# A change to a kernel

A Trainium2 kernel in raw Bass. Each change is traced through the code before it is run; then its result is given, and at the end why.

## The inputs

From the reference program:

~~~python
kernel_name = 'mk_xattn_ffn_d2_seqx_r8_b441b2'
~~~

The reference program's inputs, by name, type and shape:

~~~text
x: float32 [16, 64, 512]
ctx_4096: float32 [16, 64, 512]
pos_BxS2: int32 [16, 64]
mask_BxSxS2_ik0: int32 [16, 64, 64]
L0_xattn_Wq: float32 [512, 4096]
L0_xattn_Wk: float32 [512, 1024]
L0_xattn_Wv: float32 [512, 1024]
L0_xattn_Wo: float32 [4096, 512]
L0_ffn_w_gate: float32 [256, 512]
L0_ffn_s_wgate: float32 [256]
L0_ffn_w_up: float32 [256, 512]
L0_ffn_s_wup: float32 [256]
L0_ffn_w_down: float32 [512, 256]
L0_ffn_s_wdown: float32 [512]
L0_ffn_inv_gate: float32 [512]
L0_ffn_inv_up: float32 [512]
L0_ffn_inv_inter: float32 [256]
L1_xattn_Wq: float32 [1536, 512]
L1_xattn_Wk: float32 [384, 512]
L1_xattn_Wv: float32 [384, 512]
L1_xattn_Wo: float32 [512, 1536]
L1_ffn_gate: float32 [8, 16]
L1_ffn_kernel: float32 [512, 512]
L1_ffn_bias: float32 [512]
L1_ffn_lora_A: float32 [16, 32, 512]
L1_ffn_lora_B: float32 [16, 512, 32]
L1_ffn_lora_A_shared: float32 [32, 512]
L1_ffn_lora_B_shared: float32 [512, 32]
~~~

## The kernel

This version passes the check below. Parts that the changes do not touch are left out, as marked.

~~~python
from contextlib import ExitStack
import concourse.bass as bass
from concourse import mybir
P = 128
F32 = mybir.dt.float32
F32R = mybir.dt.float32r
BF16 = mybir.dt.bfloat16
I32 = mybir.dt.int32
U8 = mybir.dt.uint8
ALU = mybir.AluOpType
ACT = mybir.ActivationFunctionType
AX = mybir.AxisListType.X
B, S, E = 16, 64, 512
TOK = B * S
NT = TOK // P
KE = E // P
MAX_POS = 512
EPS = 1e-5
# ... lines 19 to 22 left out
NLORA, RANK = 16, 32
class Job:
    def __init__(self, kind, chunk, head, half, piece, slot):
        self.kind, self.chunk, self.head, self.half, self.piece, self.slot = kind, chunk, head, half, piece, slot
class Layer:
    def __init__(self, name, groups, dim, pieces, chunks, offsets, split_slots):
        self.name, self.groups, self.dim, self.pieces, self.chunks = name, groups, dim, pieces, chunks
        self.rope = self.full = dim == P
        self.scale = float(dim) ** -0.5
        self.no = 4 if self.full else 3
        self.nw = len(chunks)
        self.body_chunks = [("o", c) for c in range(self.no)] + [("w", c) for c in range(self.nw)]
        self.ring = len(self.body_chunks) // 2
        self.first_chunks = list(range(self.no, self.no + self.nw))
        self.split_slots = split_slots
        self.at = 1 if self.full else 4
        self.jobs = []
        for half in range(2):
            for i, c in enumerate(chunks):
                for piece in range(pieces if c in "KV" else 1):
                    self.jobs.append(Job(c[0], i, int(c[1]) if c[0] == "q" else 0, half, piece,
                                         (1 + 4 * half + offsets[i]) % 8))
        qk = v = done = 0
        for n, j in enumerate(self.jobs):
            j.n = n
            if j.kind == "V":
                j.own, v = v, v + 1
            else:
                j.own, qk = qk, qk + 1
                done += 2 if j.kind == "q" and not self.full else 1
                j.done = done
        self.nj, self.nqk, self.nv = len(self.jobs), done, v
    def cols(self, c):
        return P if self.chunks[c][0] == "q" else self.dim
    def in_slot(self, s):
# ... lines 58 to 64 stand in the diff
    if isinstance(value, int) and value <= 0:
        return
    eng.wait_ge(sem, value)
def build(nc, x, ctxT, pos, mask, w0, o0, wf, rows_f, w1, o1, gcol, eye32, kern, bias, la, lb, las, lbs, table, out):
    with ExitStack() as ctx:
        def sb(name, shape, dt=F32):
            return ctx.enter_context(nc.sbuf_tensor(name, shape, dt))
        def sem(name):
            return ctx.enter_context(nc.semaphore(name))
        hidh = sb("hidh", [P, KE, B, 2, S], F32R)
        hidl = sb("hidl", [P, KE, B, 2, S], F32R)
        xres = sb("xres", [P, NT, E])
        qt = sb("qt", [P, B, 4, S])
# ... lines 78 to 80 left out
        raw = sb("raw", [P, RING, 512])
# ... lines 82 to 87 left out
        pth = sb("pth", [P, 512], F32R)
        ptl = sb("ptl", [P, 512], F32R)
        ath = sb("ath", [P, 2, 4, P], F32R)
        atl = sb("atl", [P, 2, 4, P], F32R)
        vt = sb("vt", [P, 2, 512])
        qc = sb("qc", [P, 2, 512])
        qs = sb("qs", [P, 2, 512])
        sm = sb("sm", [P, 2, 512])
        hidden = sb("hidden", [P, B, S], U8)
        ident = sb("ident", [P, P])
        stats = sb("stats", [P, NT, 6])
        mv = sb("mv", [P, NT, 2])
        veps = sb("veps", [P, NT])
        rstd = sb("rstd", [P, NT])
# ... lines 102 to 116 left out
        ps_s = ctx.enter_context(nc.psum_tensor("ps_s", [P, 2, 4, P], F32))
        ps_t = ctx.enter_context(nc.psum_tensor("ps_t", [P, 512], F32))
        ps_a = ctx.enter_context(nc.psum_tensor("ps_a", [P, 512], F32))
        ps_y = ctx.enter_context(nc.psum_tensor("ps_y", [P, 512], F32))
        ps_p = ctx.enter_context(nc.psum_tensor("ps_p", [P, 2, 512], F32))
        ps_v = ctx.enter_context(nc.psum_tensor("ps_v", [P, 4, P], F32))
        names = ["x_loaded", "ctx_loaded", "pos_loaded", "mask_loaded", "table_loaded", "consts_loaded", "ffn_rows",
                 "ident_zero", "ident_ready", "consts_set", "places_made", "placef_ready", "pos_ok",
                 "hidden_ready", "table_hi", "table_lo", "onehot", "rope_ps", "rope_out",
                 "ctx_hi", "ctx_lo", "pad_zero", "out_stored0", "out_stored1"]
        s = {n: sem(n) for n in names}
        ln = {n: sem(f"ln_{n}") for n in ["stats", "aggr", "veps", "rstd", "normed", "xT_ready", "xT_hi", "xT_lo"]}
        XT = {0: 0, 2: NT, 3: 2 * NT}
        layer_sems = ["w_hi", "w_lo", "o_hi", "o_lo_pool", "o_lo_dve", "proj", "qk_ready", "vt_ready", "vT", "v_hi", "v_lo", "scores", "rowmax", "shifted", "exps", "rowsum", "rinv", "probs",
                      "probsT", "pT_hi", "pT_lo", "attnT", "at_hi", "at_lo", "y_ready", "y_added"]
        for L in (L0, L1):
            more = ["swapped", "cosined", "sined", "masked"] if L is L0 else []
            L.s = {n: sem(f"{L.name}_{n}") for n in layer_sems + more}
            L.loaded = [sem(f"{L.name}_loaded{r}") for r in range(L.ring)]
        f_names = ["w_hi", "w_lo", "xb", "xs", "amax", "scale", "rscale", "scaled", "q", "qT", "qT_ok", "gu",
# ... lines 137 to 144 left out
        w_names = {L0.name: w0, L1.name: w1}
        def w_view(t, L, c, k):
            return t[:, c, 0:KE * L.cols(c)].rearrange("p (k m) -> p k m", k=KE)[:, k, :]
# ... lines 148 to 151 left out
        def v_view(t, L):
            n = NT if L is L0 else B
            return t[:, 0:n * L.dim].rearrange("p (n d) -> p n d", n=n)
        def dest(L, j):
            if j.kind == "K":
                at = 512 * (j.half * L.pieces + j.piece)
                return kt[0:L.dim, at:at + 512].rearrange("p (b q) -> p b q", b=8)
            return qt[0:L.dim, 8 * j.half:8 * j.half + 8, j.head, :]
        def by_batch(ap):
            return ap.rearrange("p (b q) -> p b q", b=8)
        qt_flat = qt[:, :, :, :].rearrange("p b h q -> p (b h q)")
# ... lines 163 to 170 stand in the diff
        slots = qt_flat.rearrange("p (a n) -> p a n", n=512)
        inv_rows = cos[:, :].rearrange("p (m n) -> p m n", m=2)
        inv_inter = sin[:, 0:256]
# ... lines 174 to 178 left out
        iqTh = pth[:, 0:2 * 2 * P].rearrange("p (a k n) -> p a k n", a=2, k=2)
        flat_h, flat_l = (z[:, :, :, :, :].rearrange("p k b s q -> p (k b s q)") for z in (hidh, hidl))
        xf_h, xf_l = (z[:, 0:4096].rearrange("p (k n) -> p k n", k=KE) for z in (flat_h, flat_l))
        la_raw = [qc[:, 0, :], qc[:, 1, :], qs[:, 0, :], qs[:, 1, :]]
        lb_raw = [cos[:, 0:512], cos[:, 512:1024], sin[:, 0:512], sin[:, 512:1024]]
        las_raw = raw[:, 4, 0:KE * RANK]
        lbs_raw = vt[96:128, 1, :]
        bias_row = vt[:, 0, :]
# ... lines 187 to 190 left out
        be_h, be_l = wh, wl
        kn_h, kn_l = ([f[:, 7680:8192], w[:, 3, :], w[:, 4, :], f[:, 4096:4608]] for f, w in ((flat_h, wh), (flat_l, wl)))
        GROUPS = [(0, 3), (3, 6), (6, 8)]
# ... lines 194 to 214 stand in the diff
                        continue
                    if i >= L.ring:
                        pk, pc = L.body_chunks[i - L.ring]
                        before = (L.s["w_lo"], L.nw * (g + 1) + pc + 1) if pk == "w" else o_lo(L, g, pc)
# ... lines 219 to 242 stand in the diff
            for c in range(6):
                if c >= RING:
                    sp.wait_ge(f["w_lo"], c - RING + 1)
                sp.dma_start(raw[:, c % RING, :], wf[c]).then_inc(L0.loaded[c % RING], 16)
            sp.wait_ge(L0.s["cosined"], L0.nqk * L0.groups)
            sp.wait_ge(L0.s["sined"], L0.nqk * L0.groups)
            sp.wait_ge(L0.s["scores"], NT * L0.groups)
            for dst, at, n in [(inv_rows[:, 0, :], 0, 512), (inv_rows[:, 1, :], 512, 512), (inv_inter, 1024, 256),
# ... lines 251 to 256 stand in the diff
            sp.wait_ge(f["added"], NT)
            sp.wait_ge(ln["xT_ready"], XT[2] + NT)
            for dst, c in ((qc, 0), (qs, 2)):
                sp.dma_start(dst[:, :, :], la[:, c:c + 2, :]).then_inc(r["a_loaded"], 16)
            for dst, c in ((cos, 0), (sin, 2)):
                sp.dma_start(dst[:, :], lb[:, c * E:c * E + 2 * E]).then_inc(r["b_loaded"], 16)
            sp.wait_ge(f["w_lo"], 6)
            sp.dma_start(las_raw, las).then_inc(r["small_loaded"], 16)
            sp.wait_ge(L1.s["vT"], L1.nv * L1.groups)
            sp.dma_start(lbs_raw, lbs).then_inc(r["small_loaded"], 16)
            sp.dma_start(bias_row, bias.partition_broadcast(P)).then_inc(r["bias_loaded"], 16)
            for c in range(1, 3):
                sp.wait_ge(*o_lo(L1, L1.groups - 1, c))
            sp.dma_start(raw[:, 0:4, :], kern).then_inc(r["k_loaded"], 16)
            for t in range(NT):
                sp.wait_ge(r["final"], t + 1)
                sp.dma_start(out[t], qs[:, t % 2, :]).then_inc(s[f"out_stored{t % 2}"], 16)
            for i in range(2):
                sp.wait_ge(s[f"out_stored{i}"], 16 * (NT // 2))
        def product(pe, dst, ops, n, total, frees=None):
            for i, (a, b) in enumerate(ops):
                last = pe.matmul(dst, a, b, start=(n == 0 and i == 0), stop=(n == total - 1 and i == len(ops) - 1))
            return last
        def three(ah, al, bh, bl):
            return [(ah, bh), (ah, bl), (al, bh)]
        def pe_transpose_x(pe, p, t):
# ... lines 283 to 289 stand in the diff
            pg = g if j.n >= 2 else g - 1
            if prev.kind == "V":
                need(pe, L.s["vt_ready"], L.nv * pg + prev.own + 1)
            elif L.rope:
                need(pe, L.s["swapped"], 2 * (L.nqk * pg + prev.own + 1))
                need(pe, L.s["cosined"], L.nqk * pg + prev.own + 1)
            else:
                need(pe, L.s["qk_ready"], L.nqk * pg + prev.done)
            pe.wait_ge(L.s["w_lo"], L.nw * g + j.chunk + 1)
            for k in range(KE):
                if j.kind == "q" or L is L0:
                    src = 1 if j.kind == "q" else 0
                    rh, rl = (t[:, k, 8 * j.half:8 * j.half + 8, src, :] for t in (hidh, hidl))
                else:
                    b0 = 8 * j.half + 4 * j.piece
                    rh, rl = (t[:, k, b0:b0 + 4, :, :] for t in (hidh, hidl))
                ops = three(w_view(wh, L, j.chunk, k), w_view(wl, L, j.chunk, k), rh, rl)
                last = product(pe, ps_p[0:L.cols(j.chunk), j.n % 2, :], ops, k, KE)
            last.then_inc(L.s["proj"], 1)
# ... lines 309 to 369 left out
        def pe_slot(pe, L, g, t, first, last):
# ... lines 371 to 387 left out
            if t == 0 or not last:
                for j in L.in_slot(t):
                    pe_job(pe, L, g if t == 0 else g + 1, j)
# ... lines 391 to 394 left out
            elif not last:
                pe_probsT(pe, L, g + 1, 0)
            if last and t > 0:
# ... lines 398 to 404 stand in the diff
                    pe_job(pe, L, 0, j)
                if t == 4:
                    for j in L.vjobs(0)[1:]:
                        pe_vT(pe, L, 0, j)
        def pe_layer(pe, L, beside_last):
# ... lines 410 to 417 left out
            for t in range(NT):
                pe_slot(pe, L, L.groups - 1, t, False, True)
                beside_last(t)
# ... lines 421 to 428 stand in the diff
                    for k in range(4):
# ... lines 430 to 441 stand in the diff
                    pe.wait_ge(f["q"], 2 * t + m + 1)
                    need(pe, f["qT_ok"], 2 * t + m - 1)
                    for k in range(KE):
                        last = pe.transpose(ps_p[:, m, k * P:k * P + P], slots[:, 2 * m + t % 2, k * P:k * P + P], ident[:, :])
# ... lines 446 to 467 left out
            pe.wait_ge(f["w_lo"], 6)
# ... lines 469 to 496 left out
            def set_B(m):
                t0, t1 = GROUPS[m]
# ... lines 499 to 520 left out
            pe.wait_ge(L1.s["at_lo"], L1.at * NT * L1.groups)
            pe.wait_ge(L1.s["shifted"], NT * L1.groups)
            for m, (t0, t1) in enumerate(GROUPS):
                pe.wait_ge(ln["xT_lo"], XT[3] + t1)
# ... lines 525 to 543 left out
        def act_hi_x(act, p, t):
            act.wait_ge(ln["xT_ready"], XT[p] + t + 1)
            dst, src = x_dst(p, t, hidh, xf_h)
            act.activation(dst, src, ACT.Copy).then_inc(ln["xT_hi"], 1)
# ... lines 548 to 562 left out
        def act_first_splits(act, L, chunks):
            for c in chunks:
                i = L.first_chunks[c]
                act.wait_ge(L.loaded[i % L.ring], 16 * (1 if c < L.ring else 2))
                src, dst = split_ends(L, i, wh, oh)
                act.activation(dst, src, ACT.Copy).then_inc(L.s["w_hi"], 1)
        def act_splits(act, L, g, t, wanted):
            for i, (kind, c) in enumerate(L.body_chunks):
                if L.split_slots[i] != t or kind != wanted:
                    continue
                act.wait_ge(L.loaded[i % L.ring], 16 * chunk_count(L, g, i))
# ... lines 574 to 576 left out
        def act_job(act, L, g, j):
            act.wait_ge(L.s["proj"], L.nj * g + j.n + 1)
            src = ps_p[0:L.dim, j.n % 2, :]
            if j.kind == "V":
                n = L.nv * g + j.own
                need(act, L.s["vT"], n - 1)
                act.activation(vt[0:L.dim, j.own % 2, :], src, ACT.Copy).then_inc(L.s["vt_ready"], 1)
                return
            n = L.nqk * g + j.own
            if L.rope:
                need(act, L.s["qk_ready"], n - 1)
                for h in range(2):
                    act.activation(qs[64 * h:64 * h + 64, j.own % 2, :], ps_p[64 - 64 * h:128 - 64 * h, j.n % 2, :],
                                   ACT.Copy).then_inc(L.s["swapped"], 1)
            else:
                need(act, L.s["scores"], NT * (g - 1) + 4 if j.half == 0 else NT * g)
                act.activation(dest(L, j), by_batch(src), ACT.Copy).then_inc(L.s["qk_ready"], 1)
                if j.kind == "q":
                    act.activation(qt[32 * j.head:32 * j.head + 32, 8 * j.half:8 * j.half + 8, 3, :],
                                   by_batch(ps_p[96:128, j.n % 2, :]), ACT.Copy).then_inc(L.s["qk_ready"], 1)
# ... lines 597 to 603 left out
        def act_exp(act, L, g, t):
# ... lines 605 to 607 left out
            act.activation(sm[:, t % 2, 0:n], sm[:, t % 2, 0:n], ACT.Exp, scale=L.scale).then_inc(L.s["exps"], 1)
        def act_probsT(act, L, g, t):
# ... lines 610 to 616 left out
            else:
                act.activation(pth[:, :], ps_t[:, :], ACT.Copy).then_inc(L.s["pT_hi"], 1)
# ... lines 619 to 653 left out
        def act_first(act, L, slots_of):
            for t in slots_of:
                if t == 4:
                    act_v(act, L, 0, L.vjobs(0)[0])
                for j in L.in_slot(t):
                    act_job(act, L, 0, j)
                if t == 4:
                    for j in L.vjobs(0)[1:]:
                        act_v(act, L, 0, j)
# ... lines 663 to 671 left out
                act_slot(act, L, L.groups - 1, t, False, True)
                beside_last(t)
        @block.scalar
# ... lines 675 to 693 stand in the diff
                        act.wait_ge(L0.s["proj"], L0.nj * L0.groups)
                    act.wait_ge(L0.loaded[t % RING], 16 * (loads_before_ffn(t % RING) + t // RING + 1))
                    act.activation(wh[:, t, :], raw[:, t % RING, :], ACT.Copy).then_inc(f["w_hi"], 1)
# ... lines 697 to 722 left out
            def down_scaled(t):
                act.wait_ge(f["down"], t + 1)
                need(act, f["added"], t - 1)
                act.activation(qs[:, t % 2, :], ps_y[:, :], ACT.Copy, scale=qscale[:, t, 2:3]).then_inc(f["down_scaled"], 1)
# ... lines 727 to 750 left out
            def hi_A():
                act.wait_ge(L1.s["proj"], L1.nj * L1.groups)
# ... lines 753 to 759 left out
            def hi_kernel(chunks):
                act.wait_ge(r["k_loaded"], 16)
                for k in chunks:
                    act.activation(kn_h[k], raw[:, k, :], ACT.Copy).then_inc(r["k_hi"], 1)
# ... lines 764 to 806 left out
            for m, (t0, t1) in enumerate(GROUPS):
# ... lines 808 to 819 left out
                if m == 0:
                    for t in range(6, 8):
                        act_hi_x(act, 3, t)
        def sub_lo(eng, dst, src, hi):
            return eng.tensor_tensor(dst, src, hi.bitcast(F32), ALU.subtract)
        def dve_norm(dve, p, t):
            n = NT * p + t + 1
            dve.bn_stats(stats[:, t, :], xres[:, t, :]).then_inc(ln["stats"], 1)
            dve.wait_ge(ln["stats"], n)
# ... lines 829 to 849 stand in the diff
               .then_inc(L.s["cosined"], 1)
        def dve_rope(dve, L, g, j):
            n = L.nqk * g + j.own
            dve.wait_ge(L.s["sined"], n + 1)
            dve.wait_ge(L.s["cosined"], n + 1)
            need(dve, L.s["scores"], NT * (g - 1) + 4 if j.half == 0 else NT * g)
            dve.tensor_tensor(dest(L, j), by_batch(qc[:, j.own % 2, :]), by_batch(qs[:, j.own % 2, :]), ALU.add).then_inc(L.s["qk_ready"], 1)
        def dve_v(dve, L, g, j):
            dve.wait_ge(L.s["v_hi"], L.nv * g + j.own + 1)
            sub_lo(dve, v_dst(vl, L, j), ps_v[:, :, 0:L.dim], v_dst(vh, L, j)).then_inc(L.s["v_lo"], 1)
# ... lines 860 to 888 left out
        def dve_probsT(dve, L, g, t):
            u = NT * g + t
            if L is L0:
                for b in range(2):
                    dve.wait_ge(L.s["pT_hi"], 2 * u + b + 1)
                    rr, cc = slice(64 * b, 64 * b + 64), slice(256 * b, 256 * b + 256)
                    sub_lo(dve, ptl[rr, cc], ps_t[rr, 0:256], pth[rr, cc]).then_inc(L.s["pT_lo"], 1)
            else:
                dve.wait_ge(L.s["pT_hi"], u + 1)
                sub_lo(dve, ptl[:, :], ps_t[:, :], pth[:, :]).then_inc(L.s["pT_lo"], 1)
        def dve_attn(dve, L, g, t):
            u = NT * g + t
            dve.wait_ge(L.s["at_hi"], L.at * (u + 1))
            for (src, dst), (_, hi) in zip(attn_ends(L, t, atl), attn_ends(L, t, ath)):
                sub_lo(dve, dst, src, hi).then_inc(L.s["at_lo"], 1)
        def dve_splits(dve, L, g):
            for c in range(1, L.no, 2):
                dve.wait_ge(L.s["o_hi"], L.no * g + c + 1)
                src, dst = split_ends(L, c, wl, ol)
                sub_lo(dve, dst, src, oh[:, c, :]).then_inc(L.s["o_lo_dve"], 1)
        def dve_y(dve, L, g, t):
# ... lines 910 to 912 left out
            dve.tensor_tensor(xres[:, t, :], ps_y[:, :], xres[:, t, :], ALU.add).then_inc(L.s["y_added"], 1)
# ... lines 914 to 953 left out
        def dve_first(dve, L, slots_of):
            for t in slots_of:
                if t == 4:
                    dve_v(dve, L, 0, L.vjobs(0)[0])
                for j in L.in_slot(t):
                    if L.rope and j.kind != "V":
                        dve_cos(dve, L, 0, j)
                        if t < 7:
                            dve_rope(dve, L, 0, j)
                if t == 4:
                    for j in L.vjobs(0)[1:]:
                        dve_v(dve, L, 0, j)
        def dve_layer(dve, L, after_y, beside_last, ahead=lambda t: None):
# ... lines 967 to 982 left out
                ahead(t)
        @block.vector
        def _(dve):
# ... lines 986 to 993 stand in the diff
            dve.tensor_copy(posf, pos_raw).then_inc(s["pos_ok"], 1)
            dve.wait_ge(s["pos_ok"], 1)
            dve.tensor_scalar(wrap, posf, 0.0, float(MAX_POS), ALU.is_lt, ALU.mult).then_inc(s["pos_ok"], 1)
            dve.wait_ge(s["pos_ok"], 2)
            dve.tensor_tensor(posf, posf, wrap, ALU.add).then_inc(s["pos_ok"], 1)
            dve.wait_ge(s["pos_ok"], 3)
            dve.tensor_scalar(posf, posf, 0.0, float(MAX_POS - 1), ALU.max, ALU.min).then_inc(s["pos_ok"], 1)
            dve.wait_ge(s["pos_ok"], 4)
# ... lines 1002 to 1022 stand in the diff
            sub_lo(dve, gcl[:, :, :], gcols[:, :, :], gch[:, :, :]).then_inc(r["g_cols"], 1)
            def xb(t):
                return slots[:, 7, 256 * (t % 2):256 * (t % 2) + 256].bitcast(BF16)
            def normed(t):
                dve.wait_ge(ln["rstd"], NT + t + 1)
                need(dve, f["xs"], 2 * (t - 1))
                dve.tensor_scalar(xb(t), xres[:, t, :], mv[:, t, 0:1], rstd[:, t:t + 1], ALU.subtract, ALU.mult)\
                   .then_inc(f["xb"], 1)
            def after_l0(t):
                dve.wait_ge(L0.s["y_added"], NT * (L0.groups - 1) + t + 1)
                dve_norm(dve, 1, t)
# ... lines 1034 to 1054 left out
            def gate_up_scaled(t):
                dve.wait_ge(f["gu"], t + 1)
                for m, name in enumerate(("g", "u")):
                    dve.scalar_tensor_tensor(slots[:, 4, 256 * m:256 * m + 256], ps_a[:, INTER * m:INTER * m + INTER],
                                             qscale[:, t, m:m + 1], sgu_rows[m], ALU.mult, ALU.mult).then_inc(f[name], 1)
            def swiglu(t):
# ... lines 1061 to 1063 left out
                dve.tensor_tensor(slots[:, 5, 0:256], slots[:, 4, 0:256], slots[:, 5, 256:512], ALU.mult).then_inc(f["swiglu"], 1)
                dve.wait_ge(f["swiglu"], 3 * t + 2)
                dve.wait_ge(f["u"], t + 1)
                dve.tensor_tensor(slots[:, 5, 256:512], slots[:, 5, 0:256], slots[:, 4, 256:512], ALU.mult).then_inc(f["swiglu"], 1)
# ... lines 1068 to 1084 left out
            def added(t):
                dve.wait_ge(f["o"], t + 1)
                dve.tensor_tensor(xres[:, t, :], xres[:, t, :], qs[:, t % 2, :], ALU.add).then_inc(f["added"], 1)
            dve.wait_ge(s["ffn_rows"], 6 * 16)
# ... lines 1089 to 1112 left out
            def lo_set_A(pair):
                dve.wait_ge(r["ae_hi"], 3 * pair + 3)
                src = ps_v[:, :, :].rearrange("p a b -> p (a b)").rearrange("p (k n) -> p k n", k=2)
                for m, (t0, t1) in enumerate(GROUPS):
                    c = (slice(None), slice(2 * pair, 2 * pair + 2), m, slice(0, RANK * (t1 - t0)))
                    sub_lo(dve, ae_l[c], src[:, :, RANK * t0:RANK * t1], ae_h[c]).then_inc(r["ae_lo"], 1)
# ... lines 1119 to 1147 left out
            def after_l1(t):
                dve.wait_ge(L1.s["y_added"], NT * (L1.groups - 1) + t + 1)
# ... lines 1150 to 1157 left out
            for m, (t0, t1) in enumerate(GROUPS):
# ... lines 1159 to 1165 left out
                for i in range(n):
                    rr, cc = slice(RANK * i, RANK * i + RANK), slice(P * i, P * i + P)
                    sub_lo(dve, atl[rr, 0, i, :], ps_a[rr, cc], ath[rr, 0, i, :]).then_inc(r["ax_lo"], 1)
# ... lines 1169 to 1171 left out
                for t in range(t0, t1):
                    dve.wait_ge(r["y"], t + 1)
                    need(dve, s[f"out_stored{t % 2}"], 16 * (t // 2))
                    dve.tensor_tensor(qs[:, t % 2, :], y_bank(t), bias_row, ALU.add).then_inc(r["biased"], 1)
                    dve.wait_ge(r["biased"], t + 1)
                    dve.tensor_tensor(qs[:, t % 2, :], qs[:, t % 2, :], xres[:, t, :], ALU.add).then_inc(r["final"], 1)
                    if t < 2:
                        dve_lo_x(dve, 3, 6 + t)
        def pool_rstd(pool, p, t):
            pool.wait_ge(ln["veps"], NT * p + t + 1)
            pool.tensor_tensor(rstd[:, t:t + 1], veps[:, t:t + 1], mhalf[:, t:t + 1], ALU.pow).then_inc(ln["rstd"], 1)
        def pool_first_splits(pool, L, chunks):
            for c in chunks:
                i = L.first_chunks[c]
                pool.wait_ge(L.s["w_hi"], c + 1)
                src, dst = split_ends(L, i, wl, ol)
                sub_lo(pool, dst, src, split_ends(L, i, wh, oh)[1]).then_inc(L.s["w_lo"], 1)
        def pool_splits(pool, L, g, t, wanted):
            for i, (kind, c) in enumerate(L.body_chunks):
                if L.split_slots[i] != t or kind != wanted or (kind == "o" and c % 2):
                    continue
                if kind == "w":
                    pool.wait_ge(L.s["w_hi"], L.nw * (g + 1) + c + 1)
# ... lines 1195 to 1197 left out
                sub_lo(pool, dst, src, split_ends(L, i, wh, oh)[1])\
                    .then_inc(L.s["w_lo" if kind == "w" else "o_lo_pool"], 1)
        def pool_sin(pool, L, g, j):
            n = L.nqk * g + j.own
            pool.wait_ge(L.s["swapped"], 2 * (n + 1))
            pool.tensor_tensor(qs[:, j.own % 2, :], qs[:, j.own % 2, :], sin[:, 512 * j.half:512 * j.half + 512], ALU.mult)\
                .then_inc(L.s["sined"], 1)
        def pool_probs(pool, L, g, t):
# ... lines 1206 to 1209 left out
            pool.tensor_tensor(v, v, rinv[:, t % 2, :].unsqueeze(2).to_broadcast([P, 4, keys]), ALU.mult)\
                .then_inc(L.s["probs"], 1)
        def pool_slot(pool, L, g, t, first, last):
# ... lines 1213 to 1218 left out
            if L.rope and (t == 0 or not last):
                for j in L.in_slot(t):
                    if j.kind != "V":
                        pool_sin(pool, L, g if t == 0 else g + 1, j)
            if not last:
                pool_splits(pool, L, g, t, "w")
            elif t + 2 < NT:
# ... lines 1226 to 1232 stand in the diff
            pool_probs(pool, L, 0, 0)
            for t in range(NT):
                pool_slot(pool, L, 0, t, True, False)
# ... lines 1236 to 1242 left out
        def _(pool):
            pool.iota(places[:, :], [[P, 4]], base=0, channel_multiplier=1).then_inc(s["places_made"], 1)
            pool.memset(ident[:, :], 0.0).then_inc(s["ident_zero"], 1)
# ... lines 1246 to 1259 stand in the diff
                pool.wait_ge(f["xb"], t + 1)
                for m in range(2):
                    need(pool, f["qT"], 2 * (t - 2) + m + 1)
                    pool.tensor_tensor(slots[:, 2 * m + t % 2, :], xb(t), inv_rows[:, m, :], ALU.mult).then_inc(f["xs"], 1)
            def beside_l0(t):
                if t < 6:
                    pool.wait_ge(f["w_hi"], t + 1)
                    sub_lo(pool, wl[:, t, :], raw[:, t % RING, :], wh[:, t, :]).then_inc(f["w_lo"], 1)
                if t > 1:
                    pool_rstd(pool, 1, t - 2)
            pool_layer(pool, L0, beside_l0)
            pool.wait_ge(s["ffn_rows"], 6 * 16)
            smoothed(0)
            pool_rstd(pool, 1, NT - 2)
            pool_rstd(pool, 1, NT - 1)
            for i in range(NT + 3):
                if i + 1 < NT:
                    smoothed(i + 1)
                if 2 <= i <= NT + 1:
                    t = i - 2
                    pool.wait_ge(f["down_scaled"], t + 1)
                    pool.tensor_tensor(qs[:, t % 2, :], qs[:, t % 2, :], sdown_row, ALU.mult).then_inc(f["o"], 1)
                if i == NT:
                    pool_first_splits(pool, L1, range(0, 1))
                if 1 <= i <= NT:
# ... lines 1285 to 1287 left out
                    pool.tensor_tensor(slots[:, 6, INTER * (t % 2):INTER * (t % 2) + INTER], slots[:, 5, 0:128].bitcast(BF16),
                                       inv_inter, ALU.mult).then_inc(f["is"], 1)
# ... lines 1290 to 1295 left out
            def beside_l1(t):
                if t > 1:
                    pool_rstd(pool, 3, t - 2)
                for name, c in {1: ["a0", "a1", "a2"], 2: ["a3", "b0"], 3: ["b1", "b2"], 4: ["b3"], 6: ["k0", "k1"], 7: ["k2"]}.get(t, []):
                    srcs, his, los = operands[name]
                    pool.wait_ge(r[name + "_hi"], int(c) + 1)
                    sub_lo(pool, los[int(c)], srcs[int(c)], his[int(c)]).then_inc(r[name + "_lo"], 1)
# ... lines 1303 to 1312 left out
            for t in range(NT - 2, NT):
                pool_rstd(pool, 3, t)
            pool.wait_ge(r["k_hi"], KE)
            sub_lo(pool, kn_l[3], raw[:, 3, :], kn_h[3]).then_inc(r["k_lo"], 1)
def kernel(x, ctx_4096, pos_BxS2, mask_BxSxS2_ik0, L0_xattn_Wq, L0_xattn_Wk, L0_xattn_Wv, L0_xattn_Wo, L0_ffn_w_gate,
# ... lines 1318 to 1320 left out
    import numpy as np
    import concourse.bacc as bacc
    from concourse.bass_utils import run_bass_kernel_spmd
    a = np.asarray
    def tall(w):
        return a(w).reshape(-1, P, a(w).shape[1]).transpose(1, 0, 2)
    def group_weights(L, wq, wk, wv):
        q = tall(wq).reshape(P, KE, L.groups, 4, L.dim).transpose(2, 3, 0, 1, 4)
# ... lines 1329 to 1335 stand in the diff
            if name in "KV":
                w[:, c, :, :KE * L.dim] = (k if name == "K" else v).reshape(L.groups, P, -1)
            else:
                i = int(name[1])
                w[:, c] = np.concatenate([q[:, i], q[:, 3, :, :, 32 * i:32 * i + 32]], axis=-1).reshape(L.groups, P, -1)
        return w
    def thirds(wo):
        wo = wo.reshape(L1.groups, 4, L1.dim, E)
        return np.stack([np.concatenate([wo[:, i], wo[:, 3, 32 * i:32 * i + 32]], axis=1) for i in range(3)], axis=1)
    inv_freq = (np.float32(1.0) / np.float32(10000.0) ** (np.arange(0, 128, 2, dtype=np.float32) / np.float32(128))).astype(np.float32)
    ang = (np.arange(MAX_POS, dtype=np.float32)[:, None] * inv_freq[None, :]).astype(np.float32)
    c, sn = np.cos(ang).astype(np.float32), np.sin(ang).astype(np.float32)
    tab = np.stack([np.concatenate([c, c], 1), np.concatenate([-sn, sn], 1)], axis=1)
    tab = tab.reshape(4, P, 2, P).transpose(1, 0, 2, 3).reshape(P, 1024)
    gate_t, up_t = tall(a(L0_ffn_w_gate).T).reshape(P, 2, 512), tall(a(L0_ffn_w_up).T).reshape(P, 2, 512)
    down_t = tall(a(L0_ffn_w_down).T)
    ffn = np.concatenate([gate_t, up_t, down_t], axis=1).transpose(1, 0, 2)
    gate = a(L1_ffn_gate)
    gcol = np.repeat(gate.T.reshape(4, 4, 1, NT), RANK, axis=2).reshape(4, P, NT).transpose(1, 0, 2)
    arrays = {
        "x": a(x).reshape(NT, P, E),
        "ctxT": tall(a(ctx_4096).reshape(TOK, E).T),
        "pos": a(pos_BxS2).reshape(TOK),
        "mask": a(mask_BxSxS2_ik0).transpose(1, 0, 2),
        "w0": group_weights(L0, L0_xattn_Wq, L0_xattn_Wk, L0_xattn_Wv),
        "o0": a(L0_xattn_Wo).reshape(L0.groups, 4, L0.dim, E),
        "wf": ffn,
        "rows_f": np.concatenate([a(L0_ffn_inv_gate), a(L0_ffn_inv_up), a(L0_ffn_inv_inter), a(L0_ffn_s_wgate),
                                  a(L0_ffn_s_wup), a(L0_ffn_s_wdown)]),
        "w1": group_weights(L1, a(L1_xattn_Wq).T, a(L1_xattn_Wk).T, a(L1_xattn_Wv).T),
        "o1": thirds(a(L1_xattn_Wo).T),
        "gcol": gcol,
        "eye32": np.tile(np.eye(RANK, dtype=np.float32), (4, 1)),
        "kern": tall(L1_ffn_kernel),
        "bias": a(L1_ffn_bias),
        "la": tall(a(L1_ffn_lora_A).reshape(NLORA * RANK, E)),
        "lb": tall(a(L1_ffn_lora_B).transpose(0, 2, 1).reshape(NLORA * RANK, E)).reshape(P, 4 * E),
        "las": tall(a(L1_ffn_lora_A_shared).T).reshape(P, KE * RANK),
# ... lines 1374 to 1383 left out
~~~

## The check

Each version is built for the chip and then run in the instruction-level simulator with its race detector on. The run must end, and the outputs must be finite and agree with the reference within bounds. A version can fail by a data race, a semaphore race, a deadlock, NaN or inf, wrong values, a read of memory that it has not written, or a refusal by the build. The simulator fills memory that was never written with NaN and refuses most reads of bytes that still belong to an earlier tile.

## Change 1, to the kernel above

~~~diff
--- before.py
+++ after.py
@@ -58,7 +58,7 @@
         return [j for j in self.jobs if j.slot == s]
     def vjobs(self, half):
         return [j for j in self.jobs if j.kind == "V" and j.half == half]
-L0 = Layer("l0", 8, 128, 1, ["K", "q0", "q1", "V", "q2", "q3"], [0, 0, 1, 2, 2, 3], [0, 0, 0, 0, 0, 0, 1, 2, 2, 3])
+L0 = Layer("l0", 8, 128, 1, ["V", "K", "q0", "q1", "q2", "q3"], [0, 0, 1, 2, 2, 3], [0, 0, 0, 0, 0, 0, 0, 1, 2, 2])
 L1 = Layer("l1", 4, 96, 2, ["K", "q0", "q1", "V", "q2"], [0, 1, 1, 2, 3], [0, 0, 0, 0, 0, 1, 1, 2])
 RING = max(L0.ring, L1.ring)
 def need(eng, sem, value):
@@ -163,8 +163,8 @@
         ctx_raw = qt_flat.rearrange("p (k n) -> p k n", k=KE)
         mask_raw = kt[:, 0:1024].bitcast(I32).rearrange("p (b k) -> p b k", b=B)
         pos_raw = kt[:, 1024:2048].bitcast(I32)
-        posf = vt[:, :, :].rearrange("p a b -> p (a b)")
-        wrap = qs[:, :, :].rearrange("p a b -> p (a b)")
+        posf = qs[:, :, :].rearrange("p a b -> p (a b)")
+        wrap = qc[:, :, :].rearrange("p a b -> p (a b)")
         table_raw = sm[:, :, :].rearrange("p a b -> p (a b)")
         tabh = vh[:, 0:1024].rearrange("p (k c d) -> p k c d", k=4, c=2)
         tabl = vl[:, 0:1024].rearrange("p (k c d) -> p k c d", k=4, c=2)
@@ -194,21 +194,25 @@
         def y_bank(t):
             return ps_s[:, t % 2, :, :].rearrange("p a b -> p (a b)")
         def x_bank(p, t):
-            return ps_s[:, t % 2, :, :].rearrange("p a b -> p (a b)") if p == 2 else ps_p[:, t % 2, :]
+            return ps_p[:, t % 2, :] if p == 3 else ps_s[:, t % 2, :, :].rearrange("p a b -> p (a b)")
+        def x_normed(p, t):
+            return (sm if p == 0 else qc)[:, t % 2, :]
         def x_dst(p, t, hid, flat):
             bank = x_bank(p, t)
             if p == 3:
                 return flat[:, :, P * t:P * t + P], bank.rearrange("p (k n) -> p k n", k=KE)
             return hid[:, :, 2 * t:2 * t + 2, 1, :], bank.rearrange("p (k b q) -> p k b q", k=KE, b=2)
         block = ctx.enter_context(nc.Block())
+        def load(sp, L, i, src, cols, before):
+            if before:
+                sp.wait_ge(*before)
+            sp.dma_start(raw[:, i % L.ring, 0:cols], src).then_inc(L.loaded[i % L.ring], 16)
+        def load_first(sp, L, chunks):
+            for c in chunks:
+                load(sp, L, L.first_chunks[c], w_names[L.name][0, c, :, 0:KE * L.cols(c)], KE * L.cols(c),
+                     (L.s["w_lo"], 1) if c == L.ring else None)
         def load_layer(sp, L):
             w_dram, o_dram = w_names[L.name], o_names[L.name]
-            def load(i, src, cols, before):
-                if before:
-                    sp.wait_ge(*before)
-                sp.dma_start(raw[:, i % L.ring, 0:cols], src).then_inc(L.loaded[i % L.ring], 16)
-            for c, i in enumerate(L.first_chunks):
-                load(i, w_dram[0, c, :, 0:KE * L.cols(c)], KE * L.cols(c), (L.s["w_lo"], 1) if c == L.ring else None)
             def body(g, last):
                 for i, (kind, c) in enumerate(L.body_chunks):
                     if last and kind == "w":
@@ -219,24 +223,29 @@
                     else:
                         before = (L.s["w_lo"], L.nw * g + L.body_chunks[i + L.ring][1] + 1)
                     if kind == "w":
-                        load(i, w_dram[g + 1, c, :, 0:KE * L.cols(c)], KE * L.cols(c), before)
+                        load(sp, L, i, w_dram[g + 1, c, :, 0:KE * L.cols(c)], KE * L.cols(c), before)
                     else:
-                        load(i, o_dram[g, c], 512, before)
+                        load(sp, L, i, o_dram[g, c], 512, before)
             body(0, False)
             with sp.Fori(1, L.groups - 1) as g:
                 body(g, False)
             body(L.groups - 1, True)
         @block.sync
         def _(sp):
-            for t in range(NT):
-                sp.dma_start(xres[:, t, :], x[t]).then_inc(s["x_loaded"], 16)
             sp.dma_start(pos_raw, pos.partition_broadcast(P)).then_inc(s["pos_loaded"], 16)
             sp.dma_start(table_raw, table).then_inc(s["table_loaded"], 16)
-            sp.dma_start(ctx_raw, ctxT).then_inc(s["ctx_loaded"], 16)
+            load_first(sp, L0, [0])
+            for k in range(KE):
+                sp.dma_start(ctx_raw[:, k, :], ctxT[:, k, :]).then_inc(s["ctx_loaded"], 16)
+            load_first(sp, L0, [1])
             for half in range(2):
                 sp.dma_start(mask_raw[64 * half:64 * half + 64], mask).then_inc(s["mask_loaded"], 16)
+                for t in range(4 * half, 4 * half + 4):
+                    sp.dma_start(xres[:, t, :], x[t]).then_inc(s["x_loaded"], 16)
+            load_first(sp, L0, [2, 3, 4])
             sp.dma_start(gcols[:], gcol).then_inc(s["consts_loaded"], 16)
             sp.dma_start(eyes[:], eye32).then_inc(s["consts_loaded"], 16)
+            load_first(sp, L0, [5])
             load_layer(sp, L0)
             for c in range(2, 4):
                 sp.wait_ge(*o_lo(L0, L0.groups - 1, c))
@@ -251,6 +260,7 @@
                                (sgu_rows[0], 1280, 256), (sgu_rows[1], 1536, 256), (sdown_row, 1792, 512)]:
                 sp.dma_start(dst, rows_f[at:at + n].partition_broadcast(P)).then_inc(s["ffn_rows"], 16)
             sp.wait_ge(f["w_lo"], 6)
+            load_first(sp, L1, range(L1.nw))
             load_layer(sp, L1)
             sp.wait_ge(f["o"], NT)
             sp.wait_ge(f["u"], NT)
@@ -283,7 +293,7 @@
             pe.wait_ge(ln["normed"], XT[p] + t + 1)
             need(pe, ln["xT_lo"], XT[p] + t - 1)
             for k in range(KE):
-                last = pe.transpose(x_bank(p, t)[:, k * P:k * P + P], qc[:, t % 2, k * P:k * P + P], ident[:, :])
+                last = pe.transpose(x_bank(p, t)[:, k * P:k * P + P], x_normed(p, t)[:, k * P:k * P + P], ident[:, :])
             last.then_inc(ln["xT_ready"], 1)
         def pe_job(pe, L, g, j):
             prev = L.jobs[(j.n - 2) % L.nj]
@@ -398,7 +408,7 @@
                 pe_output(pe, L, g, t - 1)
         def pe_first(pe, L, p, slots_of):
             for t in slots_of:
-                pe.wait_ge(ln["xT_lo"], XT[p] + (NT // 2 if t <= 4 and p == 2 else NT))
+                pe.wait_ge(ln["xT_lo"], XT[p] + (NT // 2 if t <= 4 else NT))
                 if t == 4:
                     pe_vT(pe, L, 0, L.vjobs(0)[0])
                 for j in L.in_slot(t):
@@ -421,8 +431,7 @@
             pe_output(pe, L, L.groups - 1, NT - 1)
         @block.tensor
         def _(pe):
-            pe.wait_ge(s["table_lo"], 1)
-            for half in range(2):
+            def rope_tables(half):
                 pe.wait_ge(s["onehot"], 4 * (half + 1))
                 need(pe, s["rope_out"], 2 * half)
                 for c in range(2):
@@ -430,12 +439,21 @@
                         ops = [(tabh[:, k, c, :], oh[:, k, :]), (tabl[:, k, c, :], oh[:, k, :])]
                         last = product(pe, ps_s[:, c].rearrange("p a b -> p (a b)"), ops, k, 4)
                     last.then_inc(s["rope_ps"], 1)
+            pe.wait_ge(s["table_lo"], 1)
+            rope_tables(0)
+            pe.wait_ge(s["ctx_lo"], KE)
+            pe_job(pe, L0, 0, L0.jobs[0])
+            rope_tables(1)
+            pe_job(pe, L0, 0, L0.jobs[1])
             pe.wait_ge(s["ident_ready"], 1)
-            for t in range(NT):
+            pe.wait_ge(s["rope_out"], 4)
+            for t in range(4):
                 pe_transpose_x(pe, 0, t)
-            pe.wait_ge(s["ctx_lo"], KE)
+            pe_first(pe, L0, 0, range(2, 5))
+            for t in range(4, 8):
+                pe_transpose_x(pe, 0, t)
+            pe_first(pe, L0, 0, range(5, 8))
             pe.wait_ge(s["pad_zero"], 1)
-            pe_first(pe, L0, 0, range(1, 8))
             pe_layer(pe, L0, lambda t: None)
             def quant_T(t):
                 for m in range(2):
@@ -675,19 +693,28 @@
         def _(act):
             act.wait_ge(s["table_loaded"], 16)
             act.activation(vh[:, 0:1024], table_raw, ACT.Copy).then_inc(s["table_hi"], 1)
-            act.wait_ge(s["ctx_loaded"], 16)
+            act_first_splits(act, L0, range(1))
             for k in range(KE):
+                act.wait_ge(s["ctx_loaded"], 16 * (k + 1))
                 act.activation(hidh[:, k, :, 0, :], ctx_raw[:, k, :].rearrange("p (b q) -> p b q", b=B), ACT.Copy)\
                    .then_inc(s["ctx_hi"], 1)
-            for half in range(2):
+            act_first_splits(act, L0, range(1, 2))
+            def rope_tables(half):
                 for c, dst in enumerate((cos, sin)):
                     act.wait_ge(s["rope_ps"], 2 * half + c + 1)
                     act.activation(dst[:, 512 * half:512 * half + 512], ps_s[:, c].rearrange("p a b -> p (a b)"),
                                    ACT.Copy).then_inc(s["rope_out"], 1)
-            for t in range(NT):
+            rope_tables(0)
+            act_job(act, L0, 0, L0.jobs[0])
+            rope_tables(1)
+            act_job(act, L0, 0, L0.jobs[1])
+            for t in range(4):
                 act_hi_x(act, 0, t)
-            act_first_splits(act, L0, range(L0.nw))
-            act_first(act, L0, range(1, 8))
+            act_first_splits(act, L0, range(2, L0.nw))
+            act_first(act, L0, range(2, 5))
+            for t in range(4, 8):
+                act_hi_x(act, 0, t)
+            act_first(act, L0, range(5, 8))
             def ffn_weights(t):
                 if t < 6:
                     if t == 0:
@@ -829,21 +856,18 @@
             dve.bn_aggr(mv[:, t, :], stats[:, t, :]).then_inc(ln["aggr"], 1)
             dve.wait_ge(ln["aggr"], n)
             dve.tensor_scalar(veps[:, t:t + 1], mv[:, t, 1:2], EPS, None, ALU.add).then_inc(ln["veps"], 1)
+        def ctx_lo(eng, k):
+            sub_lo(eng, hidl[:, k, :, 0, :], ctx_raw[:, k, :].rearrange("p (b q) -> p b q", b=B), hidh[:, k, :, 0, :])\
+                .then_inc(s["ctx_lo"], 1)
         def normed_x(eng, p, t):
             eng.wait_ge(ln["rstd"], NT * p + t + 1)
             need(eng, ln["xT_ready"], XT[p] + t - 1)
-            eng.tensor_scalar(qc[:, t % 2, :], xres[:, t, :], mv[:, t, 0:1], rstd[:, t:t + 1], ALU.subtract, ALU.mult)\
+            eng.tensor_scalar(x_normed(p, t), xres[:, t, :], mv[:, t, 0:1], rstd[:, t:t + 1], ALU.subtract, ALU.mult)\
                .then_inc(ln["normed"], 1)
         def dve_lo_x(dve, p, t):
             dve.wait_ge(ln["xT_hi"], XT[p] + t + 1)
             dst, src = x_dst(p, t, hidl, xf_l)
             sub_lo(dve, dst, src, x_dst(p, t, hidh, xf_h)[0]).then_inc(ln["xT_lo"], 1)
-        def dve_x(dve, p):
-            normed_x(dve, p, 0)
-            for t in range(NT):
-                if t + 1 < NT:
-                    normed_x(dve, p, t + 1)
-                dve_lo_x(dve, p, t)
         def dve_cos(dve, L, g, j):
             dve.wait_ge(L.s["swapped"], 2 * (L.nqk * g + j.own + 1))
             dve.tensor_tensor(qc[:, j.own % 2, :], ps_p[:, j.n % 2, :], cos[:, 512 * j.half:512 * j.half + 512], ALU.mult)\
@@ -986,8 +1010,6 @@
             dve.memset(low[:, :], -1e9 / L0.scale).then_inc(s["consts_set"], 1)
             dve.memset(mhalf[:, :], -0.5).then_inc(s["consts_set"], 1)
             dve.memset(kt[:, 2048:2048 + S], 0.0)
-            dve.memset(pth[:, :].bitcast(F32), 0.0).then_inc(s["consts_set"], 1)
-            dve.memset(ptl[:, :].bitcast(F32), 0.0).then_inc(s["consts_set"], 1)
             dve.wait_ge(s["places_made"], 1)
             dve.tensor_copy(placef[:, :], places[:, :]).then_inc(s["placef_ready"], 1)
             dve.wait_ge(s["pos_loaded"], 16)
@@ -1002,21 +1024,50 @@
             dve.wait_ge(s["table_hi"], 1)
             sub_lo(dve, vl[:, 0:1024], table_raw, vh[:, 0:1024]).then_inc(s["table_lo"], 1)
             dve.wait_ge(s["placef_ready"], 1)
-            for half in range(2):
-                if half:
-                    dve.wait_ge(s["rope_ps"], 2)
+            def onehots(half):
+                need(dve, s["rope_ps"], 2 * half)
                 for k in range(4):
                     dve.tensor_scalar(oh[:, k, :], posf[:, 512 * half:512 * half + 512], placef[:, k:k + 1], None,
                                       ALU.is_equal).then_inc(s["onehot"], 1)
+            onehots(0)
+            for k in range(1, KE, 2):
+                dve.wait_ge(s["ctx_hi"], k + 1)
+                ctx_lo(dve, k)
+            onehots(1)
             dve.wait_ge(s["mask_loaded"], 32)
             dve.tensor_scalar(hidden[:, :, :], mask_raw, 0.0, None, ALU.is_equal).then_inc(s["hidden_ready"], 1)
             dve.wait_ge(s["hidden_ready"], 1)
             dve.memset(kt[:, 1024:1024 + S], 0.0).then_inc(s["pad_zero"], 1)
-            for t in range(NT):
-                dve.wait_ge(s["x_loaded"], 16 * (t + 1))
-                dve_norm(dve, 0, t)
-            dve_x(dve, 0)
-            dve_first(dve, L0, range(1, 8))
+            def norms(t0, t1):
+                for t in range(t0, t1 + 2):
+                    if t < t1:
+                        dve.wait_ge(s["x_loaded"], 16 * (t + 1))
+                        dve.bn_stats(stats[:, t, :], xres[:, t, :]).then_inc(ln["stats"], 1)
+                    if t0 <= t - 1 < t1:
+                        dve.wait_ge(ln["stats"], t)
+                        dve.bn_aggr(mv[:, t - 1, :], stats[:, t - 1, :]).then_inc(ln["aggr"], 1)
+                    if t0 <= t - 2:
+                        dve.wait_ge(ln["aggr"], t - 1)
+                        dve.tensor_scalar(veps[:, t - 2:t - 1], mv[:, t - 2, 1:2], EPS, None, ALU.add).then_inc(ln["veps"], 1)
+            norms(0, 4)
+            normed_x(dve, 0, 0)
+            normed_x(dve, 0, 1)
+            dve.wait_ge(s["rope_out"], 4)
+            dve_cos(dve, L0, 0, L0.jobs[1])
+            for t in range(4):
+                dve_lo_x(dve, 0, t)
+                if t < 2:
+                    normed_x(dve, 0, t + 2)
+            dve_rope(dve, L0, 0, L0.jobs[1])
+            norms(4, 8)
+            normed_x(dve, 0, 4)
+            normed_x(dve, 0, 5)
+            dve_first(dve, L0, range(2, 5))
+            for t in range(4, 8):
+                dve_lo_x(dve, 0, t)
+                if t < 6:
+                    normed_x(dve, 0, t + 2)
+            dve_first(dve, L0, range(5, 8))
             dve.wait_ge(s["consts_loaded"], 32)
             dve.tensor_copy(gch[:, :, :], gcols[:, :, :]).then_inc(r["g_cols"], 1)
             dve.wait_ge(r["g_cols"], 1)
@@ -1226,7 +1277,7 @@
                 pool_probs(pool, L, g, t + 2)
         def pool_layer(pool, L, beside_last):
             if L.rope:
-                for t in range(1, 8):
+                for t in range(2, 8):
                     for j in L.in_slot(t):
                         if j.kind != "V":
                             pool_sin(pool, L, 0, j)
@@ -1246,14 +1297,22 @@
             pool.wait_ge(s["ident_zero"], 1)
             pool.affine_select(out=ident[:, :], in_=ident[:, :], compare_op=ALU.not_equal, fill=1.0, base=0,
                                pattern=[[-1, P]], channel_multiplier=1).then_inc(s["ident_ready"], 1)
-            for k in range(KE):
+            pool.memset(pth[:, :].bitcast(F32), 0.0).then_inc(s["consts_set"], 1)
+            pool.memset(ptl[:, :].bitcast(F32), 0.0).then_inc(s["consts_set"], 1)
+            pool_first_splits(pool, L0, range(1))
+            for k in range(0, KE, 2):
                 pool.wait_ge(s["ctx_hi"], k + 1)
-                sub_lo(pool, hidl[:, k, :, 0, :], ctx_raw[:, k, :].rearrange("p (b q) -> p b q", b=B),
-                       hidh[:, k, :, 0, :]).then_inc(s["ctx_lo"], 1)
+                ctx_lo(pool, k)
+            pool_first_splits(pool, L0, range(1, 2))
             pool.wait_ge(s["consts_set"], 4)
-            for t in range(NT):
+            for t in range(4):
                 pool_rstd(pool, 0, t)
-            pool_first_splits(pool, L0, range(L0.nw))
+            pool.wait_ge(s["rope_out"], 4)
+            pool_sin(pool, L0, 0, L0.jobs[1])
+            pool_first_splits(pool, L0, range(2, 4))
+            for t in range(4, 8):
+                pool_rstd(pool, 0, t)
+            pool_first_splits(pool, L0, range(4, L0.nw))
             def xb(t):
                 return slots[:, 7, 256 * (t % 2):256 * (t % 2) + 256].bitcast(BF16)
             def smoothed(t):
@@ -1329,7 +1388,7 @@
         k = tall(wk).reshape(P, KE, L.groups, L.dim).transpose(2, 0, 1, 3)
         v = tall(wv).reshape(P, KE, L.groups, L.dim).transpose(2, 0, 1, 3)
         if L.full:
-            w = np.stack([k, q[:, 0], q[:, 1], v, q[:, 2], q[:, 3]], axis=1)
+            w = np.stack([v, k, q[:, 0], q[:, 1], q[:, 2], q[:, 3]], axis=1)
             return w.reshape(L.groups, 6, P, KE * L.dim)
         w = np.zeros((L.groups, L.nw, P, KE * P), q.dtype)
         for c, name in enumerate(L.chunks):
~~~

### Trace

1. Hunks in order.
 - L0: chunk order becomes V, K, q0..q3. Offsets are unchanged; `split_slots` ends `0, 1, 2, 2`.
 - `posf` moves from `vt` to `qs`, `wrap` from `qs` to `qc`.
 - `x_bank`: p 0 moves from `ps_p` to `ps_s`. `x_normed` puts p 0 in `sm`. `load`/`load_first` are lifted out of `load_layer`.
 - SP: a new load order; ctx as four DMAs on `ctx_loaded`; L1 gets its own `load_first`.
 - PE: `pe_first` half wait for p 0; V0 projected between the rope tables and K0 after them; transposes in two halves.
 - ACT: the matching order.
 - DVE: `ctx_lo` for odd k, `norms`, `dve_x` removed, `pth`/`ptl` memsets removed.
 - Pool: takes those memsets, `ctx_lo` for even k, the K0 sine, splits in pieces; `pool_layer` starts at slot 2.
 - Host: the weight stack is reordered.

2. Job table. Slot is `(1 + 4 * half + offsets[i]) % 8`. Half 0: V n0 and K n1 in slot 1, q0 n2 in slot 2, q1 n3 and q2 n4 in slot 3, q3 n5 in slot 4. Half 1: V n6 and K n7 in slot 5, q0 n8 in 6, q1 n9 and q2 n10 in 7, q3 n11 in 0. Totals stay nj 12, nqk 10, nv 2. The host `[v, k, q[:, 0], ...]` matches the chunk index, and every L0 chunk is 128 columns wide. Data and index agree.

3. First-chunk ring. `first_chunks` is 4..9 and ring is 5, so raw slots are 4,0,1,2,3,4. Chunk 5 reuses slot 4 and waits `w_lo` 1, which Pool's split of chunk 0 gives. ACT waits 16, and 32 for chunk 5. Body load o0 waits `w_lo` 2 (slot 0, chunk 1), w0 waits 6. Pool splits pieces 0; 1; 2-3; 4-5, so the count rises in chunk order. L1's first loads still come after `f["w_lo"]` 6. Closed.

4. Does the early V job destroy `posf`? It no longer can, since `posf` is in `qs`. Then the K0 job writes `qs[:, 0]`: ACT waits `proj` 2, and PE issues job 1 after `rope_tables(1)`, which waits `onehot` 8. All eight reads of both `posf` halves are therefore done. `wrap` in `qc` is read before `pos_ok` 3, which DVE waits for; `dve_cos` of K0 writes `qc[:, 0]` much later. Closed.

5. `sm` holds `table_raw` and then the normed x. ACT's read is covered by `table_hi`, awaited by DVE. DVE's own read increments `table_lo`; PE waits that before `rope_ps`, and DVE's `onehots(1)` waits `rope_ps` 2. `normed_x(dve, 0, 0)` follows. The buffers alternate on `need(eng, ln["xT_ready"], t - 1)`: t=2 needs 1, t=7 needs 6. Softmax use of `sm` needs scores, which PE issues after all transposes. Closed.

6. `ps_s` sharing. `rope_tables(0)` fills both banks; ACT drains them (`rope_out` 1, 2); the second table needs 2; the transposes wait `rope_out` 4. Transpose t needs `xT_lo` t-1, so bank t%2 has been read by both ACT and DVE. `pe_first` at 5 waits `xT_lo` 8 before any later scores. `ps_p` holds V0 in bank 0 and K0 in bank 1; job 2 waits `vt_ready` 1, job 3 waits `swapped` 2 and `cosined` 1. No two engines meet in a bank, which the Trainium skill's PSUM page calls an error.

7. `ctx_raw` lies in `qt`, `mask_raw` and `pos_raw` in `kt`. PE's job 0 waits `ctx_lo` 4, two from Pool and two from DVE, and only the full total meets it. The first `qt` write is q0's rope, behind that. K0's rope writes `kt[0:512]` after `hidden_ready` was awaited by the same engine. The pad memset on `kt[1024:1088]` comes after `pos_ok` 1. ACT waits `ctx_loaded` 16(k+1) with four DMAs possibly in flight on one semaphore. The Trainium skill's DMA page warns that a smaller total can be filled by a later DMA's early engines. The unchanged-style `x_loaded` waits use the same shape on the same SP queue and the kernel passes with them, so the simulator evidently honours that; a residual risk on silicon rather than in this check.

8. `consts_set` 4: DVE `low` and `mhalf`, Pool `pth` and `ptl`. The wait takes the whole total. The memsets precede Pool's `rstd`, which DVE awaits, then PE transposes, then scores and ACT's `pT_hi`; so ACT's later writes to `pth` are ordered after the zeros. Any lower wait on `consts_set` would be in left-out lines.

9. Deadlock walk of the prologue.
 - ACT: table, split 0, ctx 0-3, split 1, rope 0 (needs `onehot` 4 and `table_lo`), V0, rope 1, K0, hi_x 0-3, splits 2-5, slots 2-4, hi_x 4-7, slots 5-7.
 - Pool: split 0, ctx 0 and 2, split 1, `rstd` 0-3, K0 sine, splits 2-3, `rstd` 4-7, splits 4-5.
 - DVE: onehots 0, ctx 1 and 3, onehots 1, norms 0-3, normed 0, 1, K0 cosine, lo_x and normed 2, 3, K0 rope (needs `sined` 1, Pool has passed it), norms 4-7, normed 4, 5 (`rstd` 5, 6; Pool needs `w_hi` 4, which ACT gives after hi_x 3).
 - PE: transposes 0-3, q0 (`w_lo` 3), q1, q2, vT, q3, transposes 4-7.
 No engine waits for something behind its own wait. In slot 3, act q2 (own 3) needs `qk_ready` 2: K0 and q0. In slot 4, q3 needs 3. Closed.

10. `norms(4, 8)`: t=4 stats only; t=5 aggr of 4 waits `stats` 5; t=6 veps of 4 waits `aggr` 5; t=9 veps of 7 waits `aggr` 8. Right.

11. Slot 7 now holds two roped jobs, q1 and q2, and `if t < 7` skips both ropes. ACT's q2 (own 8) needs `qk_ready` 7: five of half 0, K1, q0, all present. Both cosines use separate `qc` halves. ACT's q3 (own 9) in slot 0 needs 8, so q1's rope must precede q3's cosine in `dve_layer`, left out. In the old order slot 1 held K and q0, and slot 2's q1 needed K's rope; had steady state roped slot t-1 after slot t's cosine, the old order would have locked. So a generic loop handles the new pair; that it covers slot 7 to 0 in the same way is not printed.

12. `split_slots`: q0's weights split in slot 0 for use in slot 2, q1 in 1, q2 and q3 in 2 for slots 3 and 4. Last uses are slots 6, 7, 7 and 0, all earlier. q0's load (i=6) waits o1's low split by DVE, in slot 0. Whether `dve_splits` comes before anything needing ACT after that split is in left-out lines. The overwrite wait (574-576) is left out as well.

13. V in steady state: V0 lies in `vt[0]` from slot 1, V1 in `vt[1]` from slot 5. ACT's `need(act, L.s["vT"], n - 1)` guards the reuse: n=2 needs 1. A job after V waits `vt_ready`. Earlier arrival does no harm.

14. `dve_x` is removed; its only printed caller is the removed p 0 call. The p 2 path is left out, yet `pe_first` already had a half wait for it, which suggests separate calls.

15. Weighing. Every printed handoff closes. The riskiest new access is K0's write to `qs` over `posf`, closed by `pe.wait_ge(s["onehot"], 4 * (half + 1))` before job 1. What remains open is the steady-state order in left-out lines: the slot 7 ropes and the slot 0 split of q0, where a deadlock would be the likeliest failure. The forecast is a pass.

Verdict before the run: it passes the check (chance of passing: 77 in 100).

### Result

The version failed with a semaphore race.

~~~text
SemaphoreRace: Activation (I-4146) waits for semaphore $101 ctx_loaded >= 16, which can be met by SP (I-55) (incremented it to 16) and also by SP (I-58) (incremented it to 64): on hardware the wait may pass after either.
~~~

## Trying a fix

The message says Activation's wait for `ctx_loaded` >= 16 can be met by SP's I-55, which brings it to 16, or by I-58, which brings it to 64. Change 1 split ctx into four DMAs on that semaphore, with `16 * (k + 1)` awaited per slice. Nothing holds back DMAs 2 to 4, so their increments can fill a partial count. Step 7 named this hazard but excused it by `x_loaded`. Those waits formerly followed DVE's `pos_loaded` wait on a DMA queued behind all x loads; now x 4 to 7 are queued last. A repair must await whole totals. ctx can wait for 64; x 0 to 3 can join `mask_loaded`, total 96, leaving `x_loaded` to the second half. This adds no semaphore and keeps the load order.

~~~diff
--- before.py
+++ after.py
@@ -242,5 +242,5 @@
                 sp.dma_start(mask_raw[64 * half:64 * half + 64], mask).then_inc(s["mask_loaded"], 16)
                 for t in range(4 * half, 4 * half + 4):
-                    sp.dma_start(xres[:, t, :], x[t]).then_inc(s["x_loaded"], 16)
+                    sp.dma_start(xres[:, t, :], x[t]).then_inc(s["x_loaded" if half else "mask_loaded"], 16)
             load_first(sp, L0, [2, 3, 4])
             sp.dma_start(gcols[:], gcol).then_inc(s["consts_loaded"], 16)
@@ -696,5 +696,5 @@
             act_first_splits(act, L0, range(1))
             for k in range(KE):
-                act.wait_ge(s["ctx_loaded"], 16 * (k + 1))
+                act.wait_ge(s["ctx_loaded"], 16 * KE)
                 act.activation(hidh[:, k, :, 0, :], ctx_raw[:, k, :].rearrange("p (b q) -> p b q", b=B), ACT.Copy)\
                    .then_inc(s["ctx_hi"], 1)
@@ -1035,5 +1035,5 @@
                 ctx_lo(dve, k)
             onehots(1)
-            dve.wait_ge(s["mask_loaded"], 32)
+            dve.wait_ge(s["mask_loaded"], 96)
             dve.tensor_scalar(hidden[:, :, :], mask_raw, 0.0, None, ALU.is_equal).then_inc(s["hidden_ready"], 1)
             dve.wait_ge(s["hidden_ready"], 1)
@@ -1042,5 +1042,4 @@
                 for t in range(t0, t1 + 2):
                     if t < t1:
-                        dve.wait_ge(s["x_loaded"], 16 * (t + 1))
                         dve.bn_stats(stats[:, t, :], xres[:, t, :]).then_inc(ln["stats"], 1)
                     if t0 <= t - 1 < t1:
@@ -1060,4 +1059,5 @@
                     normed_x(dve, 0, t + 2)
             dve_rope(dve, L0, 0, L0.jobs[1])
+            dve.wait_ge(s["x_loaded"], 64)
             norms(4, 8)
             normed_x(dve, 0, 4)
~~~

Each wait now takes every increment its semaphore receives: 64 for ctx, 32 + 64 for the masks and x 0 to 3, 64 for x 4 to 7. No extra DMA can then satisfy it early, and SP issues all of them before any wait that depends on DVE. The risks are a left-out wait on `x_loaded` or `mask_loaded`, and a fault hidden so far in the steady state, such as the slot 7 ropes. A pass is more likely than not. Chance of passing: 69 in 100.

The patched version passed the check.

The run confirms that full-total waits pass; the patched version was not run on a chip. It cures the fault, but ACT's first context split now awaits all four loads, so the start on each slice as it lands is given up, and DVE's mask compare also awaits `x` 0 to 3, which it does not read. No run tested the `x_loaded` part alone. "now x 4 to 7 are queued last" is false: `load_first(sp, L0, [2, 3, 4])` follows. Nor "must" a repair await whole totals: SP could hold back each later load.

## Why change 1 failed

The Trainium skill's DMA page gives the rule: a DMA's engines finish independently, so with two DMAs in flight on one semaphore a partial count may be filled by the later one's early engines. It reports stale data seen on trn2, so a chip could read unlanded bytes of `ctx_raw`. Before the change, context was one DMA awaited at its full 16.

The trace in hindsight. Step 7 reached the fault and dismissed it: "The unchanged-style `x_loaded` waits use the same shape on the same SP queue and the kernel passes with them, so the simulator evidently honours that". The waits kept their shape, but their surroundings changed. All `x` loads used to be issued ahead of the position and mask loads, and DVE waited for both of those before its first `x_loaded` wait. Likely the checker took that as ordering all eight loads first.

A pass of the old kernel therefore said nothing of a partial wait with later loads still in flight, and the change moved `x` 4 to 7 out of that cover. Step 7 was right that silicon is at risk, but its "rather than in this check" was false, as was step 15's "Every printed handoff closes".

To carry over. When a change splits one DMA into several on the same semaphore, or moves such loads past a later wait, check each wait below the full total: unless the later DMAs are held back until that wait has passed, or until the DMAs that it counts have landed, or the waiting engine already knows from an earlier wait that the DMAs it counts have landed, await the full total or give the loads that are awaited apart their own semaphores.
